# A change to a kernel

A Trainium2 kernel in raw Bass. Each change is traced through the code before it is run; then its result is given, and at the end why.

## The inputs

The reference program's inputs, by name, type and shape:

~~~text
x: float32 [64, 64, 512]
cond_2048: float32 [64, 512]
L0_cond_W_emb: float32 [512, 1024]
L0_cond_b_emb: float32 [1024]
L0_cond_g_norm: float32 [512]
L0_cond_W_qkv: float32 [512, 1536]
L0_cond_g_q: float32 [32]
L0_cond_g_k: float32 [32]
L0_cond_W_out: float32 [512, 512]
L2_cond_W_ih: float32 [512, 1536]
L2_cond_W_hh: float32 [512, 1536]
L2_cond_b_ih: float32 [1536]
L2_cond_b_hh: float32 [1536]
L3_cond_coupling: float32 [512, 512]
L3_cond_bias: float32 [512]
~~~

## The kernel

This version passes the check below. Parts that the changes do not touch are left out, as marked.

~~~python
from contextlib import ExitStack
import concourse.bass as bass
from concourse import mybir
ALU = mybir.AluOpType
ACT = mybir.ActivationFunctionType
AX = mybir.AxisListType
F32 = mybir.dt.float32
F16 = mybir.dt.float16
I32 = mybir.dt.int32
WS = 64.0
PART = 128
EPS = 1e-6
HEADS = 16
DT, EPSILON, ALPHA, BETA, CLAMP = 0.01, 0.08, 0.7, 0.8, 20.0
class Pair:
    def __init__(self, n, half, u):
        self.n, self.half, self.u = n, half, u
        self.before = half - 1 if u == 0 else half
    def later(self, d, count):
        n = self.n + d
        return None if isinstance(n, int) and n >= count else n
def need(eng, sem, value):
    if isinstance(value, int) and value <= 0:
        return
    eng.wait_ge(sem, value)
def program(nc, x, cond, W_emb, b_emb, g_norm, W_qkv, g_q, g_k, W_out, W_ih, W_hh, b_ih, b_hh,
            coupling, bias, out, rows_dram):
    B, T, D = x.shape
    KC = D // PART
    G3 = W_ih.shape[1]
# ... lines 31 to 34 left out
    with ExitStack() as ctx:
        def sb(name, shape, dt=F32, stack=ctx):
            return stack.enter_context(nc.sbuf_tensor(name, shape, dt))
        def sem(name, stack=ctx):
            return stack.enter_context(nc.semaphore(name))
# ... lines 40 to 73 stand in the diff
    gq = sb("gq", [PART, 2])
    ix = sb("ix", [B, D])
    iint = sb("iint", [B, D], I32)
    ir = sb("ir", [B, D])
    igt = sb("igt", [B, D])
    i0 = sb("i0", [B, D])
    i0h = sb("i0h", [B, D], F16)
    w1 = sb("w1", [B, D])
# ... lines 82 to 106 stand in the diff
                                pattern=[[-1, PART]], channel_multiplier=1).then_inc(consts, 1)
        nc.gpsimd.iota(lidx[:, :, :], pattern=[[-1, 2], [PART, KC]], base=0, channel_multiplier=1,
# ... lines 109 to 114 stand in the diff
            act.dma_start(bemb[:, :], b_emb.rearrange("(c p) -> p c", p=PART)).then_inc(small_in, 16)
            act.dma_start(gnorm[:, :], g_norm.rearrange("(c p) -> p c", p=PART)).then_inc(small_in, 16)
            for n, g in enumerate((g_q, g_k)):
                for q in range(PART // DH):
# ... lines 119 to 129 stand in the diff
        v = nc.vector
        dve.wait_ge(cond_in, 16)
        v.tensor_scalar(ix[:, :], condtok[:, :], 1.0, 0.5, ALU.add, ALU.mult).then_inc(grid_step, 1)
        dve.wait_ge(grid_step, 1)
        v.tensor_scalar(ix[:, :], ix[:, :], float(D - 1), 0.0, ALU.mult, ALU.max).then_inc(grid_step, 1)
        dve.wait_ge(grid_step, 2)
        v.tensor_scalar(ix[:, :], ix[:, :], float(D - 1), None, ALU.min).then_inc(grid_step, 1)
        dve.wait_ge(grid_step, 3)
        v.tensor_copy(iint[:, :], ix[:, :]).then_inc(grid_step, 1)
        dve.wait_ge(grid_step, 4)
        v.tensor_copy(ir[:, :], iint[:, :]).then_inc(grid_step, 1)
        dve.wait_ge(grid_step, 5)
        v.tensor_tensor(igt[:, :], ir[:, :], ix[:, :], ALU.is_gt).then_inc(grid_step, 1)
        dve.wait_ge(grid_step, 6)
        v.tensor_tensor(i0[:, :], ir[:, :], igt[:, :], ALU.subtract).then_inc(grid_step, 1)
        dve.wait_ge(grid_step, 7)
        v.tensor_copy(i0h[:, :], i0[:, :]).then_inc(rows_ready, 1)
        v.tensor_tensor(w1[:, :], ix[:, :], i0[:, :], ALU.subtract).then_inc(w1_ready, 1)
# ... lines 148 to 159 stand in the diff
        for c in range(KC):
            v.tensor_scalar(modA[:, c, :], psE[:, c, :], bemb[:, c:c + 1], 1.0, ALU.add, ALU.add).then_inc(mod_step, 1)
            v.tensor_scalar(modB[:, c, :], psE[:, KC + c, :], bemb[:, KC + c:KC + c + 1], None, ALU.add)
# ... lines 163 to 173 stand in the diff
        pe.wait_ge(cond_in, 16)
        for c in range(KC):
            last = nc.tensor.transpose(psC[:, c, :], condtok[:, c * PART:(c + 1) * PART], ident[0:B, 0:B])
        last.then_inc(cond_T, 1)
        pe.wait_ge(w1_ready, 1)
        for c in range(KC):
            last = nc.tensor.transpose(psW[:, c, :], w1[:, c * PART:(c + 1) * PART], ident[0:B, 0:B])
        last.then_inc(w1_T, 1)
        pe.wait_ge(cond_kept, 1)
        pe.wait_ge(wemb_in, 16)
        for m in range(2 * KC):
            for c in range(KC):
# ... lines 186 to 209 stand in the diff
    qkT = sb("qkT", [PART, 2, 2, KC, PART], F16)
    S = sb("S", [PART, HEADS, T])
    mx = sb("mx", [PART, 4, 4])
    den = sb("den", [PART, HEADS])
    rden = sb("rden", [PART, HEADS])
    PT = sb("PT", [PART, 2, HEADS // 2, PART], F16)
    oT = sb("oT", [PART, 2, KC, PART], F16)
    x1 = sb("x1", [PART, 2, KC, 2, T], F16)
# ... lines 218 to 224 stand in the diff
    psS = ps("psS", [PART, 4, D])
    psO = ps("psO", [PART, KC, PART])
    psL = [psQ[:, b, :].rearrange("p (v c t) -> p v c t", v=2, c=KC) for b in range(2)]
    psP = psQ[:, 2, :].rearrange("p (c b t) -> p c b t", c=KC, b=2)
    def turned(j):
        return psS[:, j, :].rearrange("p (c n) -> p c n", c=KC)
    x_in = [sem(f"x_in{u}") for u in range(2)]
    rows_in = [sem(f"rows_in{u}") for u in range(2)]
    ssx_done, ms_done, rs_step, y_done = sem("ssx_done"), sem("ms_done"), sem("rs_step"), sem("y_done")
    xy_T, xT_kept, xa_done, xb_done = sem("xy_T"), sem("xT_kept"), sem("xa_done"), sem("xb_done")
    xn_hi, xn_ready = sem("xn_hi"), sem("xn_ready")
    qkv_done, sq_done, ssq_done, qn_done = sem("qkv_done"), sem("sq_done"), sem("ssq_done"), sem("qn_done")
    v_hi, v_ready = sem("v_hi"), sem("v_ready")
    qk_T, qk_hi, qk_ready = sem("qk_T"), sem("qk_hi"), sem("qk_ready")
    sc_done, mx_done, sub_done, exp_done = sem("sc_done"), sem("mx_done"), sem("sub_done"), sem("exp_done")
    den_done, rden_done, p_done = sem("den_done"), sem("rden_done"), sem("p_done")
    p_T, pt_hi, pt_ready = sem("p_T"), sem("pt_hi"), sem("pt_ready")
    mix_done, o_hi, o_ready = sem("mix_done"), sem("o_hi"), sem("o_ready")
# ... lines 243 to 249 stand in the diff
        def at(i):
            def pair(d):
                n = i + d
# ... lines 253 to 267 stand in the diff
            need(sp, xy_T, p.n - 1)
            sp.dma_start(xtok[p.u][:, :], x_rows(p)).then_inc(x_in[p.u], 16)
        def x_rows(p):
            return x[bass.ds(p.n * 2, 2), :, :].rearrange("b t d -> (b t) d")
        def load_rows(p):
            for b in range(2):
# ... lines 274 to 284 stand in the diff
        def settled():
            pool.sem_inc(passed, 1)
# ... lines 287 to 297 stand in the diff
                .then_inc(p_done, 1)
        def low_x1(p):
            pool.wait_ge(x1_hi, p.n * 2 + 2)
            need(pool, samp_done, p.n * 2)
            for b in range(2):
                last = settled().tensor_tensor(x1[:, 1, :, b, :], XR[:, :, :, bass.ds(p.n * 2 + b, 1)].rearrange("p t c a -> p c (t a)"),
                                       x1[:, 0, :, b, :], ALU.subtract)
# ... lines 305 to 320 stand in the diff
                add_taps(p, 0)
            if p := pair(-1):
                norm_p(p)
            if p := pair(-3):
                add_taps(p, 1)
            if p := pair(-2):
                low_x1(p)
            if p := pair(2):
                shift_x(p)
        run(pool, slot)
    @block.scalar
    def _(act):
        def a(out, in_, f=ACT.Copy, **k):
            return nc.scalar.activation(out, in_, f, **k)
# ... lines 335 to 346 stand in the diff
            a(sq[:, n, :], psQ[:, n, :], ACT.Square).then_inc(sq_done, 1)
        def high_v(p):
            act.wait_ge(qkv_done, p.n * 3 + 3)
            need(act, mix_done, p.n - 1)
            for b in range(2):
                for r in range(2):
                    src = psQ[b * T:(b + 1) * T, 2, :].rearrange("p (j r d) -> p j r d", r=2, d=DH)[:, :, r, :]
                    a(Vbd[p.u][r * T:(r + 1) * T, b, 0, :, r * DH:(r + 1) * DH], src).then_inc(v_hi, 1)
# ... lines 355 to 363 left out
        def high_o(p):
            act.wait_ge(mix_done, p.n + 1)
            need(act, proj_done, p.n)
            a(oT[:, 0, :, :], psO[:, :, :]).then_inc(o_hi, 1)
        def high_x1(p):
            act.wait_ge(x1_done, p.n * 2 + 2)
            need(act, samp_done, p.n * 2)
            for b in range(2):
                a(x1[:, 0, :, b, :], XR[:, :, :, bass.ds(p.n * 2 + b, 1)].rearrange("p t c a -> p c (t a)")).then_inc(x1_hi, 1)
        def keep_xT(p):
            act.wait_ge(xy_T, p.n + 1)
            for b in range(2):
                last = a(XR[:, :, :, bass.ds(p.n * 2 + b, 1)].rearrange("p t c a -> p c (t a)"),
                         psS[:, 2, :].rearrange("p (c b t) -> p c b t", c=KC, b=2)[:, :, b, :])
            last.then_inc(xT_kept, 1)
# ... lines 379 to 386 stand in the diff
                high_p(p)
            if p := pair(2):
                squares_x(p)
            if p := pair(0):
                squares_qk(p, 1)
            if p := pair(-1):
# ... lines 393 to 408 stand in the diff
        v = nc.vector
        STEPS = 11
        LOWS = (4, 6)
        EARLY = 4
        def low_qk(p, n):
            dve.wait_ge(qk_hi, p.n * 2 + n + 1)
            need(dve, sc_done, p.n)
            if n == 0:
                v.scalar_tensor_tensor(out=qkT[:, 1, 0, :, :], in0=turned(0), scalar=gqk[:, 0:1],
                                       in1=qkT[:, 0, 0, :, :], op0=ALU.mult, op1=ALU.subtract)
            else:
                v.tensor_tensor(qkT[:, 1, 1, :, :], turned(1), qkT[:, 0, 1, :, :], ALU.subtract).then_inc(qk_ready, 1)
        def scale_x(p):
            dve.wait_ge(rs_step, p.n * STEPS + STEPS)
# ... lines 423 to 428 stand in the diff
                need(dve, samp_done, p.n * 2 + b - 1)
            t, c = k // KC, k % KC
            e = v.tensor_scalar(E[b][:, t, c, :], rows[b][:, :], lidx[:, t, c:c + 1], None, ALU.is_equal)
            if k == 2 * KC - 1:
                e.then_inc(e_built, 1)
        def means(n, qk, x):
            if x:
                dve.wait_ge(ssx_done, x.n + 1)
                last = v.tensor_scalar(ms[:, X], ss[:, X], 1.0 / D, EPS, ALU.mult, ALU.add)
            if qk:
                dve.wait_ge(ssq_done, qk.n * 2 + 2)
# ... lines 440 to 457 left out
        def sums_qk(p, n):
            dve.wait_ge(sq_done, p.n * 2 + n + 1)
            v.tensor_reduce(ss[:, n * HEADS:(n + 1) * HEADS], sq[:, n, :].rearrange("p (h d) -> p h d", d=DH), AX.X, ALU.add)\
                .then_inc(ssq_done, 1)
# ... lines 462 to 476 left out
        def low_p(p):
            for h in range(2):
                dve.wait_ge(pt_hi, p.n * 2 + h + 1)
                hi, lo = (PT[:, i, 4 * h:4 * h + 4, :].rearrange("p (r j) n -> p r (j n)", r=2) for i in range(2))
                last = v.tensor_tensor(lo, psS[:, 2 * h:2 * h + 2, 256:512], hi, ALU.subtract)
            last.then_inc(pt_ready, 1)
        def subtract_max(p):
            sc = psS[:, :, 0:256].rearrange("p r (c k) -> p r c k", c=4)
            dve.wait_ge(sc_done, p.n + 1)
            v.tensor_reduce(mx[:, :, :], sc, AX.X, ALU.max).then_inc(mx_done, 1)
            dve.wait_ge(mx_done, p.n + 1)
            need(dve, p_T, p.n)
            v.tensor_tensor(S[:, :, :].rearrange("p (c r) k -> p r c k", r=4), sc,
# ... lines 490 to 496 stand in the diff
                            ALU.mult).then_inc(um_done, 1)
        def sum_p(p):
            dve.wait_ge(exp_done, p.n + 1)
            v.tensor_reduce(den[:, :], S[:, :, :], AX.X, ALU.add).then_inc(den_done, 1)
# ... lines 501 to 503 left out
        def low_o(p):
            dve.wait_ge(o_hi, p.n + 1)
            v.tensor_tensor(oT[:, 1, :, :], psO[:, :, :], oT[:, 0, :, :], ALU.subtract).then_inc(o_ready, 1)
        def residual(p):
            dve.wait_ge(proj_done, p.n + 1)
            dve.wait_ge(xT_kept, p.n + 1)
            for b in range(2):
                r = XR[:, :, :, bass.ds(p.n * 2 + b, 1)].rearrange("p t c a -> p c (t a)")
                v.scalar_tensor_tensor(out=r, in0=psP[:, :, b, :], scalar=1.0 / (WS * WS), in1=r,
# ... lines 513 to 523 stand in the diff
            for k in range(EARLY):
                if tap:
                    build_tap(tap, 1, k)
            if qk:
                sums_qk(qk, 0)
            if p := pair(-2):
                low_p(p)
            if qk:
                sums_qk(qk, 1)
            if x or qk:
                means(n, qk, x)
            for k in range(STEPS):
                if tap and k + EARLY < 2 * KC:
                    build_tap(tap, 1, k + EARLY)
                if x or qk:
                    rsqrt_step(n, cols, k)
                if (p := pair(-1)) and k in LOWS:
                    low_qk(p, LOWS.index(k))
            if qk:
                scale_qk(qk)
            if x:
                scale_x(x)
            if p := pair(-2):
# ... lines 547 to 552 stand in the diff
                weigh_taps(tap, 0)
            if p := pair(-1):
# ... lines 555 to 560 stand in the diff
            if x:
# ... lines 562 to 567 stand in the diff
        mm = nc.tensor.matmul
        TERMS = ((0, 0), (0, 1), (1, 0))
        def turn_qk(p):
# ... lines 571 to 574 left out
            for n in range(2):
                for c in range(KC):
                    last = nc.tensor.transpose(turned(n)[:, c, :], qn[:, n, c * PART:(c + 1) * PART], ident[:, :])
            last.then_inc(qk_T, 1)
# ... lines 579 to 584 stand in the diff
            elif n == 1:
                need(pe, qn_done, p.n * 2)
# ... lines 587 to 594 left out
            last.then_inc(qkv_done, 1)
# ... lines 596 to 660 left out
        def turn_x(p):
# ... lines 662 to 666 left out
            need(pe, xa_done, p.n)
            for n, src in ((2, xtok[p.u]), (3, yt[p.u])):
# ... lines 669 to 675 stand in the diff
                turn_p(p)
            if p := pair(0):
                project(p, 1)
            if p := pair(-1):
                turn_qk(p)
            if p := pair(-2):
                mix(p)
            if p := pair(0):
                project(p, 2)
            if p := pair(-1):
                scores(p)
            if p := pair(-3):
                sample(p, 0)
                sample(p, 1)
            if p := pair(-2):
# ... lines 691 to 701 stand in the diff
    def sb(name, shape, dt=F32, stack=ctx):
# ... lines 703 to 780 stand in the diff
    xs = sb("xs", [PART, 2, KC, B], F16)
    hs = sb("hs", [PART, 2, KC, B], F16)
    Hf = two("Hf", F)
    rz = sb("rz", [PART, 3, KC, B])
# ... lines 785 to 804 left out
    S = {n: sem("s_" + n) for n in names.split()}
    out_sent = [sem(f"out_sent{u}") for u in range(2)]
    block = ctx.enter_context(nc.Block())
# ... lines 808 to 824 left out
    def _(pe):
# ... lines 826 to 843 left out
        def gi(n, u, half):
# ... lines 845 to 850 left out
            else:
                gate_products(u, Wih, xs, 1, range(GC // 2, GC)).then_inc(S["gi_done"], 1)
        def gh(n, u, half):
# ... lines 854 to 856 left out
            else:
                gate_products(u, Whh, hs, 0, range(GC // 2, 2 * KC)).then_inc(S["rz_done"], 1)
                gate_products(u, Whh, hs, 0, range(2 * KC, GC)).then_inc(S["gn_done"], 1)
# ... lines 860 to 894 left out
    def _(act):
        def a(out, in_, f=ACT.Copy, **k):
            return nc.scalar.activation(out, in_, f, **k)
# ... lines 898 to 900 left out
        def sigmoids(n, u):
# ... lines 902 to 904 left out
            a(rz[:, 0:2, :, :], psRZ[u][:, :, :, :], ACT.Sigmoid, scale=1.0 / WS).then_inc(S["rz_sig"], 1)
            need(act, S["nz_done"], n)
            a(rz[:, 2, :, :], psRZ[u][:, 1, :, :], ACT.Sigmoid, scale=-1.0 / WS).then_inc(S["sig_done"], 1)
        def tanh_n(n):
            act.wait_ge(S["bn_done"], n + 1)
            need(act, S["nz_done"], n)
            a(nn[:, :, :], bn[:, :, :], ACT.Tanh, scale=1.0 / WS).then_inc(S["nn_done"], 1)
# ... lines 912 to 915 left out
        def stage(t, s):
# ... lines 917 to 926 left out
            a(sqs[s % 2][:, :, :], q[:, :, :], ACT.Square).then_inc(S["sq_done"], 1)
        def first():
            high_xs(0)
            a(hs[:, 0, :, :], condT[:, :, :]).then_inc(S["hs_hi"], 1)
            a(Qs[0][:, :, :], condT[:, :, :]).then_inc(S["Q_done"], 1)
# ... lines 932 to 936 left out
        def with_bias(n, u):
            need(act, S["Dr_done"], n - 1)
            act.sem_inc(S["act_passed"], 1)
            for c in range(KC):
                last = a(xbias[u][:, c, :], XR[:, bass.ds(n, 1), c, :].rearrange("p a b -> p (a b)"), ACT.Identity,
                         bias=biasT[:, c:c + 1])
            last.then_inc(S["xbias_done"], 1)
        def step(t):
# ... lines 945 to 947 left out
            a(Zp[:, :, :], Ps[t.u][:, :, :], ACT.Identity, scale=-BETA, bias=alphas[:, 0:1]).then_inc(S["Z_done"], 1)
# ... lines 949 to 952 left out
            a(Gs[:, :, :], Gd[:, :, :], scale=DT / 6).then_inc(S["Gs_done"], 1)
# ... lines 954 to 965 left out
    def _(dve):
# ... lines 967 to 969 left out
        def gate_n(n, u):
            dve.wait_ge(S["rz_sig"], n + 1)
            dve.wait_ge(S["gn_done"], n + 1)
            v.tensor_tensor(an[:, :, :], psN[u][:, 0, :, :], rz[:, 0, :, :], ALU.mult).then_inc(S["an_done"], 1)
            dve.wait_ge(S["an_done"], n + 1)
            need(dve, S["nn_done"], n)
            v.tensor_tensor(bn[:, :, :], psN[u][:, 1, :, :], an[:, :, :], ALU.add).then_inc(S["bn_done"], 1)
        def new_h(n, u):
            dve.wait_ge(S["nn_done"], n + 1)
            dve.wait_ge(S["sig_done"], n + 1)
            v.tensor_tensor(dn[:, :, :], rz[:, 2, :, :], nn[:, :, :], ALU.mult).then_inc(S["nz_done"], 1)
# ... lines 981 to 985 left out
            v.tensor_tensor(Hf[u][:, :, :], dn[:, :, :], en[:, :, :], ALU.add).then_inc(S["h_done"], 1)
        def low_t(t, s):
            dve.wait_ge(S["th_done"], t.n * 4 + s + 1)
            v.tensor_tensor(ts_[:, 1, :, :], th[:, :, :], ts_[:, 0, :, :], ALU.subtract).then_inc(S["ts_ready"], 1)
        def cubic(t, s, q):
            dve.wait_ge(S["sq_done"], t.n * 4 + s + 1)
            v.scalar_tensor_tensor(out=flat(ws[s % 2][:, :, :]), in0=flat(sqs[s % 2][:, :, :]), scalar=-3.0, in1=flat(q[:, :, :]),
                                   op0=ALU.add, op1=ALU.mult).then_inc(S["w_done"], 1)
# ... lines 994 to 1000 left out
        def step(t):
# ... lines 1002 to 1014 left out
            stt(q2, psF[:, 0, :, :], H1 / WS, rs[0]).then_inc(S["q_done"], 1)
# ... lines 1016 to 1031 left out
            stt(q3, psF[:, 1, :, :], H1 / WS, rs[1]).then_inc(S["q_done"], 1)
# ... lines 1033 to 1049 left out
            stt(q4, psF[:, 0, :, :], H2 / WS, rs[0]).then_inc(S["q_done"], 1)
# ... lines 1051 to 1070 left out
            stt(qp, psF[:, 1, :, :], DT / 6 / WS, rs[1]).then_inc(S["qp_done"], 1)
# ... lines 1072 to 1084 left out
    def _(pool):
        def settled():
            pool.sem_inc(S["passed"], 1)
            return nc.gpsimd
        def tt(out, in0, in1, op=ALU.add):
            return settled().tensor_tensor(flat(out), flat(in0), flat(in1), op)
        def low_xs(n):
            pool.wait_ge(S["xs_hi"], n + 1)
            settled().tensor_tensor(xs[:, 1, :, :].rearrange("p c b -> p (c b)"), xr(n), xs[:, 0, :, :].rearrange("p c b -> p (c b)"),
                            ALU.subtract).then_inc(S["xs_ready"], 1)
# ... lines 1095 to 1159 left out
    def _(sp):
        def step(t):
            sp.wait_ge(S["ot_done"], t.n + 1)
            for q in range(4):
                for h in range(2):
                    dst = out[h * 32:(h + 1) * 32, bass.ds(t.n, 1), :].rearrange("b a (c q f) -> b (a c) q f", q=4, f=32)[:, :, q, :]
                    src = ot[t.u][q * 32:(q + 1) * 32, :, :].rearrange("p c (h f) -> p c h f", h=2)[:, :, h, :]
                    sp.dma_start(dst, src).then_inc(out_sent[t.u], 16)
        run(sp, lambda: None, step)
        for s in out_sent:
            sp.wait_ge(s, (T // 2) * 8 * 16)
_INS = ["x", "cond_2048", "L0_cond_W_emb", "L0_cond_b_emb", "L0_cond_g_norm", "L0_cond_W_qkv", "L0_cond_g_q", "L0_cond_g_k",
        "L0_cond_W_out", "L2_cond_W_ih", "L2_cond_W_hh", "L2_cond_b_ih", "L2_cond_b_hh", "L3_cond_coupling", "L3_cond_bias"]
def kernel(**inputs):
# ... lines 1174 to 1182 left out
    shape = inputs["x"].shape
    out = nc.dram_tensor("out", shape, F32, kind="ExternalOutput").ap()
    rows = nc.dram_tensor("rows_dram", (shape[0], shape[2]), F16, kind="Internal").ap()
# ... lines 1186 to 1188 left out
~~~

## The check

Each version is built for the chip and then run in the instruction-level simulator with its race detector on. The run must end, and the outputs must be finite and agree with the reference within bounds. A version can fail by a data race, a semaphore race, a deadlock, NaN or inf, wrong values, a read of memory that it has not written, or a refusal by the build. The simulator fills memory that was never written with NaN and refuses most reads of bytes that still belong to an earlier tile.

## Change 1, to the kernel above

~~~diff
--- before.py
+++ after.py
@@ -40,34 +40,42 @@
         XR = sb("XR", [PART, T, KC, B])
         condT = sb("condT", [PART, KC, B])
         ident = sb("ident", [PART, PART])
+        Wx = sb("Wx", [PART, 2, KC, G3], F16)
+        later = dict(
+            Wih=Wx, Whh=sb("Whh", [PART, 2, KC, G3], F16), Cp=sb("Cp", [PART, 2, KC, D], F16),
+            brow=sb("brow", [PART, G3 + D], F16),
+            ones=sb("ones", [PART, B], F16), biasT=sb("biasT", [PART, KC]), alphas=sb("alphas", [PART, 1]))
         with ExitStack() as attn:
             keep = dict(
-                Wqkv=sb("Wqkv", [PART, 2, KC, G3], F16, attn), Wo=sb("Wo", [PART, 2, KC, D], F16, attn),
+                Wqkv=Wx, Wo=sb("Wo", [PART, 2, KC, D], F16, attn),
                 modA=sb("modA", [PART, KC, B], F32, attn), modB=sb("modB", [PART, KC, B], F32, attn),
                 WT=sb("WT", [PART, 2, KC, B], F32, attn), lidx=sb("lidx", [PART, 2, KC], F32, attn),
                 gqk=sb("gqk", [PART, 1], F32, attn),
                 Vbd=[sb(f"Vbd{u}", [PART, 2, 2, HEADS // 2, 64], F16, attn) for u in range(2)])
             with ExitStack() as s:
-                setup(nc, s, XR, condT, ident, keep, cond, W_emb, b_emb, g_norm, W_qkv, g_q, g_k, W_out, rows_dram)
+                setup(nc, s, XR, condT, ident, keep, later, cond, W_emb, b_emb, g_norm, W_qkv, g_q, g_k, b_ih, b_hh, bias, rows_dram)
             with ExitStack() as s:
-                attention_and_sampling(nc, s, XR, ident, keep, x, rows_dram)
+                attention_and_sampling(nc, s, XR, ident, keep, later, x, rows_dram, W_out, coupling, W_hh, W_ih)
         with ExitStack() as s:
-            recurrences(nc, s, XR, condT, ident, W_ih, W_hh, b_ih, b_hh, coupling, bias, out)
-def setup(nc, ctx, XR, condT, ident, keep, cond, W_emb, b_emb, g_norm, W_qkv, g_q, g_k, W_out, rows_dram):
+            recurrences(nc, s, XR, condT, later, out)
+def setup(nc, ctx, XR, condT, ident, keep, later, cond, W_emb, b_emb, g_norm, W_qkv, g_q, g_k, b_ih, b_hh, bias, rows_dram):
     B, D = cond.shape
     KC = D // PART
     G3 = W_qkv.shape[1]
     DH = g_q.shape[0]
-    Wqkv, Wo, modA, modB = keep["Wqkv"], keep["Wo"], keep["modA"], keep["modB"]
+    Wqkv, modA, modB = keep["Wqkv"], keep["modA"], keep["modB"]
     WT, lidx, gqk, Vbd = keep["WT"], keep["lidx"], keep["gqk"], keep["Vbd"]
+    brow, ones, biasT, alphas = later["brow"], later["ones"], later["biasT"], later["alphas"]
     def sb(name, shape, dt=F32):
         return ctx.enter_context(nc.sbuf_tensor(name, shape, dt))
     def sem(name):
         return ctx.enter_context(nc.semaphore(name))
     room = XR[:, :, :, :].rearrange("p t c b -> p (t c b)")
     wq32 = room[:, 0:KC * G3].rearrange("p (c n) -> p c n", c=KC)
-    wo32 = room[:, KC * G3:KC * (G3 + D)].rearrange("p (c n) -> p c n", c=KC)
-    we32 = room[:, KC * (G3 + D):KC * (G3 + 3 * D)].rearrange("p (c n) -> p c n", c=KC)
+    we32 = room[:, KC * G3:KC * (G3 + 2 * D)].rearrange("p (c n) -> p c n", c=KC)
+    brow32 = sb("brow32", [1, G3 + D])
+    bhh32 = sb("bhh32", [1, G3])
+    brow_lo = sb("brow_lo", [1, G3 + D], F16)
     condtok = sb("condtok", [B, D])
     bemb = sb("bemb", [PART, 2 * KC])
     gnorm = sb("gnorm", [PART, KC])
@@ -82,25 +90,32 @@
     psC = ctx.enter_context(nc.psum_tensor("psC", [PART, KC, B], F32))
     psW = ctx.enter_context(nc.psum_tensor("psW", [PART, KC, B], F32))
     psE = ctx.enter_context(nc.psum_tensor("psE", [PART, 2 * KC, B], F32))
-    cond_in, small_in, wemb_in, wqkv_in, wo_in = (sem(n) for n in ("cond_in", "small_in", "wemb_in", "wqkv_in", "wo_in"))
+    cond_in, small_in, wemb_in, bias_in = (sem(n) for n in ("cond_in", "small_in", "wemb_in", "bias_in"))
+    wqkv_in = [sem(f"wqkv_in{c}") for c in range(KC)]
+    zeros, sum_done, brow_done = sem("zeros"), sem("sum_done"), sem("brow_done")
     rows_out = sem("rows_out")
     consts = sem("consts")
     grid_step = sem("grid_step")
     rows_ready, w1_ready = sem("rows_ready"), sem("w1_ready")
     cond_T, cond_kept, w1_T, emb_done = sem("cond_T"), sem("cond_kept"), sem("w1_T"), sem("emb_done")
-    wo_plus, hi_done, mod_step, fold = sem("wo_plus"), sem("hi_done"), sem("mod_step"), sem("fold")
+    hi_done, mod_step = sem("hi_done"), sem("mod_step")
     block = ctx.enter_context(nc.Block())
     @block.sync
     def _(sp):
         sp.dma_start(condtok[:, :], cond).then_inc(cond_in, 16)
         sp.dma_start(we32, W_emb.rearrange("(c p) n -> p c n", p=PART)).then_inc(wemb_in, 16)
-        sp.dma_start(wo32, W_out.rearrange("(c p) n -> p c n", p=PART)).then_inc(wo_in, 16)
-        sp.dma_start(wq32, W_qkv.rearrange("(c p) n -> p c n", p=PART)).then_inc(wqkv_in, 16)
+        for c in range(KC):
+            sp.dma_start(wq32[:, c, :], W_qkv[c * PART:(c + 1) * PART, :]).then_inc(wqkv_in[c], 16)
         sp.wait_ge(rows_ready, 1)
         sp.dma_start(rows_dram, i0h[:, :]).then_inc(rows_out, 16)
         sp.wait_ge(rows_out, 16)
     @block.gpsimd
     def _(pool):
+        pool.dma_start(brow32[:, 0:G3], b_ih.rearrange("(a n) -> a n", a=1)).then_inc(bias_in, 16)
+        pool.dma_start(bhh32[:, :], b_hh.rearrange("(a n) -> a n", a=1)).then_inc(bias_in, 16)
+        pool.dma_start(brow32[:, G3:G3 + D], b_hh[2 * D:3 * D].rearrange("(a n) -> a n", a=1)).then_inc(bias_in, 16)
+        with nc.allow_non_contiguous_dma("a small vector, laid along the partitions"):
+            pool.dma_start(biasT[:, :], bias.rearrange("(c p) -> p c", p=PART)).then_inc(bias_in, 16)
         nc.gpsimd.memset(ident[:, :], 0.0).then_inc(consts, 1)
         pool.wait_ge(consts, 1)
         nc.gpsimd.affine_select(out=ident[:, :], in_=ident[:, :], compare_op=ALU.not_equal, fill=1.0, base=0,
@@ -109,6 +124,9 @@
                        allow_small_or_imprecise_dtypes=True).then_inc(consts, 1)
         for v in Vbd:
             nc.gpsimd.memset(v[:, :, :, :, :], 0.0).then_inc(consts, 1)
+        nc.gpsimd.memset(brow[:, :], 0.0).then_inc(zeros, 1)
+        nc.gpsimd.memset(ones[:, :], 1.0)
+        nc.gpsimd.memset(alphas[:, :], ALPHA)
     @block.scalar
     def _(act):
         with nc.allow_non_contiguous_dma("small vectors, laid along the partitions"):
@@ -119,11 +137,11 @@
                     act.dma_start(gq[q * DH:(q + 1) * DH, n:n + 1], g.rearrange("(p a) -> p a", a=1)).then_inc(small_in, 16)
         act.wait_ge(cond_T, 1)
         nc.scalar.activation(condT[:, :, :], psC[:, :, :], ACT.Copy).then_inc(cond_kept, 1)
-        act.wait_ge(wo_plus, 1)
+        act.wait_ge(sum_done, 1)
+        act.wait_ge(zeros, 1)
+        nc.scalar.activation(brow[0:1, :], brow32[:, :], ACT.Copy, scale=WS).then_inc(brow_done, 1)
         for c in range(KC):
-            nc.scalar.activation(Wo[:, 0, c, :], wo32[:, c, :], ACT.Copy, scale=WS).then_inc(hi_done, 1)
-        act.wait_ge(wqkv_in, 16)
-        for c in range(KC):
+            act.wait_ge(wqkv_in[c], 16)
             nc.scalar.activation(Wqkv[:, 0, c, :], wq32[:, c, :], ACT.Copy, scale=WS).then_inc(hi_done, 1)
     @block.vector
     def _(dve):
@@ -148,12 +166,13 @@
         dve.wait_ge(w1_T, 1)
         v.tensor_copy(WT[:, 1, :, :], psW[:, :, :])
         v.tensor_scalar(WT[:, 0, :, :], psW[:, :, :], -1.0, 1.0, ALU.mult, ALU.add)
-        dve.wait_ge(consts, 2)
-        dve.wait_ge(wo_in, 16)
-        for c in range(KC):
-            d = wo32[:, c, c * PART:(c + 1) * PART]
-            last = v.tensor_tensor(d, d, ident[:, :], ALU.add)
-        last.then_inc(wo_plus, 1)
+        dve.wait_ge(bias_in, 64)
+        v.tensor_tensor(brow32[:, 0:2 * D], brow32[:, 0:2 * D], bhh32[:, 0:2 * D], ALU.add).then_inc(sum_done, 1)
+        dve.wait_ge(brow_done, 1)
+        v.scalar_tensor_tensor(out=brow_lo[:, :], in0=brow32[:, :], scalar=WS, in1=brow[0:1, :],
+                               op0=ALU.mult, op1=ALU.subtract).then_inc(brow_done, 1)
+        dve.wait_ge(brow_done, 2)
+        v.tensor_copy(brow[32:33, :], brow_lo[:, :])
         dve.wait_ge(small_in, 16 * (2 + 2 * (PART // DH)))
         v.tensor_scalar(gqk[:, :], gq[:, 0:1], gq[:, 1:2], float(DH) ** -0.5, ALU.mult, ALU.mult)
         dve.wait_ge(emb_done, 1)
@@ -163,11 +182,10 @@
         dve.wait_ge(mod_step, KC)
         for c in range(KC):
             v.tensor_scalar(modA[:, c, :], modA[:, c, :], gnorm[:, c:c + 1], None, ALU.mult)
-        for n, (pair, w32) in enumerate(((Wo, wo32), (Wqkv, wq32))):
-            for c in range(KC):
-                dve.wait_ge(hi_done, n * KC + c + 1)
-                v.scalar_tensor_tensor(out=pair[:, 1, c, :], in0=w32[:, c, :], scalar=WS, in1=pair[:, 0, c, :],
-                                       op0=ALU.mult, op1=ALU.subtract)
+        for c in range(KC):
+            dve.wait_ge(hi_done, c + 1)
+            v.scalar_tensor_tensor(out=Wqkv[:, 1, c, :], in0=wq32[:, c, :], scalar=WS, in1=Wqkv[:, 0, c, :],
+                                   op0=ALU.mult, op1=ALU.subtract)
     @block.tensor
     def _(pe):
         pe.wait_ge(consts, 2)
@@ -186,24 +204,26 @@
                 last = nc.tensor.matmul(psE[:, m, :], we32[:, c, m * PART:(m + 1) * PART], condT[:, c, :],
                                         start=(c == 0), stop=(c == KC - 1))
         last.then_inc(emb_done, 1)
-def attention_and_sampling(nc, ctx, XR, ident, keep, x, rows_dram):
+def attention_and_sampling(nc, ctx, XR, ident, keep, later, x, rows_dram, W_out, coupling, W_hh, W_ih):
     B, T, D = x.shape
     KC = D // PART
+    G3 = W_ih.shape[1]
     DH = D // HEADS
     NP = B // 2
+    Whh, Cp, Wih = later["Whh"], later["Cp"], later["Wih"]
     Wqkv, Wo, modA, modB = keep["Wqkv"], keep["Wo"], keep["modA"], keep["modB"]
     WT, lidx, gqk, Vbd = keep["WT"], keep["lidx"], keep["gqk"], keep["Vbd"]
     def sb(name, shape, dt=F32):
         return ctx.enter_context(nc.sbuf_tensor(name, shape, dt))
     def sem(name):
         return ctx.enter_context(nc.semaphore(name))
-    xtok = [sb(f"xtok{u}", [PART, D]) for u in range(2)]
-    sqx = sb("sqx", [PART, D])
-    yt = [sb(f"yt{u}", [PART, D]) for u in range(2)]
-    xa = sb("xa", [PART, KC, 2, T])
-    xb = sb("xb", [PART, KC, 2, T])
-    xn = [sb(f"xn{u}", [PART, 2, KC, PART], F16) for u in range(2)]
-    sq = sb("sq", [PART, 2, D])
+    front = sb("front", [PART, 9, D])
+    xtok = [front[:, u, :] for u in range(2)]
+    yt = [front[:, 2 + u, :] for u in range(2)]
+    xa = front[:, 4, :].rearrange("p (c b t) -> p c b t", c=KC, b=2)
+    sq = front[:, 5:7, :]
+    xn = [front[:, 7 + u, :].bitcast(F16).rearrange("p (i c n) -> p i c n", i=2, c=KC) for u in range(2)]
+    wih32 = [front[:, 3 * j:3 * j + 3, :].rearrange("p a n -> p (a n)") for j in range(3)]
     QK, X = slice(0, 2 * HEADS), slice(2 * HEADS, 2 * HEADS + 1)
     ss, ms, rs, rt = (sb(n, [PART, 2 * HEADS + 1]) for n in ("ss", "ms", "rs", "rt"))
     qn = sb("qn", [PART, 2, D])
@@ -218,7 +238,8 @@
     rows = [sb(f"rows{u}", [PART, D], F16) for u in range(2)]
     E = [sb(f"E{u}", [PART, 2, KC, D], F16) for u in range(2)]
     um = [sb(f"um{u}", [PART, 2, KC, T]) for u in range(2)]
-    us = [sb(f"us{u}", [PART, KC, T]) for u in range(2)]
+    room = [E[u][:, :, :, :].rearrange("p t c n -> p (t c n)").bitcast(F32) for u in range(2)]
+    wo32, cp32 = (r.rearrange("p (c n) -> p c n", c=KC) for r in room)
     def ps(name, shape):
         return ctx.enter_context(nc.psum_tensor(name, shape, F32))
     psQ = ps("psQ", [PART, 3, D])
@@ -243,7 +264,16 @@
     proj_done, x1_done, x1_hi, x1_ready = sem("proj_done"), sem("x1_done"), sem("x1_hi"), sem("x1_ready")
     e_built, samp_done, um_done, us_done, x2_done = (sem(n) for n in ("e_built", "samp_done", "um_done", "us_done", "x2_done"))
     passed = sem("passed")
+    room_in = [sem(f"room_in{u}") for u in range(2)]
+    wo_plus, wo_hi, wo_lo, cT_done, cp_hi, cp_lo, whh_hi, whh_lo, wih_hi, wih_lo = (
+        sem(n) for n in ("wo_plus", "wo_hi", "wo_lo", "cT_done", "cp_hi", "cp_lo", "whh_hi", "whh_lo", "wih_hi", "wih_lo"))
+    wih_in = [sem(f"wih_in{j}") for j in range(3)]
     block = ctx.enter_context(nc.Block())
+    def turned_coupling(c):
+        return (psS[:, 0, :], psS[:, 1, :], psO[:, :, :].rearrange("p c n -> p (c n)"), psQ[:, 2, :])[c]
+    WHH = {0: (0,), 1: (1, 2), 2: (3,)}
+    LOAD_WHH = {0: (0, 1), 1: (2,), 2: (3,)}
+    WIH = {NP: (0, 1), NP + 1: (2, 3)}
     FIRST, LAST = -2, NP + 3
     LOOP0, NLOOP = 4, (NP - 3 - 4) // 2
     def run(eng, slot):
@@ -253,15 +283,15 @@
                 return Pair(n, n // 2, n % 2) if 0 <= n < NP else None
             return pair
         for i in range(FIRST, LOOP0):
-            slot(at(i))
+            slot(at(i), i)
         with eng.Fori(0, NLOOP) as it:
             for j in range(2):
                 def pair(d, j=j):
                     c = LOOP0 + j + d
                     return Pair(it * 2 + c, it + c // 2, c % 2)
-                slot(pair)
+                slot(pair, None)
         for i in range(LOOP0 + 2 * NLOOP, LAST):
-            slot(at(i))
+            slot(at(i), i)
     @block.sync
     def _(sp):
         def load_x(p):
@@ -274,11 +304,37 @@
                 need(sp, e_built, p.n * 2 + b - 1)
                 sp.dma_start(rows[b][:, :], rows_dram[bass.ds(p.n * 2 + b, 1), :].rearrange("a n -> (a n)")
                              .partition_broadcast(PART)).then_inc(rows_in[b], 16)
-        def slot(pair):
+        def load_whh(c):
+            if c == 0:
+                sp.wait_ge(cT_done, KC)
+            elif c == 1:
+                sp.wait_ge(wo_lo, 1)
+            else:
+                sp.wait_ge(whh_lo, c - 1)
+            sp.dma_start(room[1 - c % 2][:, 0:G3], W_hh[c * PART:(c + 1) * PART, :]).then_inc(room_in[1 - c % 2], 16)
+        def load_wih(c):
+            if c == 0:
+                sp.wait_ge(qkv_done, NP * 3)
+                sp.wait_ge(ssq_done, NP * 2)
+                sp.wait_ge(xy_T, NP)
+                sp.wait_ge(xn_ready, NP)
+            if c == 3:
+                sp.wait_ge(wih_lo, 1)
+            sp.dma_start(wih32[c % 3], W_ih[c * PART:(c + 1) * PART, :]).then_inc(wih_in[c % 3], 16)
+        def slot(pair, i):
             if p := pair(2):
                 load_x(p)
+            if i == FIRST:
+                sp.dma_start(cp32, coupling.rearrange("(c p) n -> p c n", p=PART)).then_inc(room_in[1], 16)
+                sp.dma_start(wo32, W_out.rearrange("(c p) n -> p c n", p=PART)).then_inc(room_in[0], 16)
             if p := pair(-2):
                 load_rows(p)
+            if i in LOAD_WHH:
+                for c in LOAD_WHH[i]:
+                    load_whh(c)
+            if i == NP:
+                for c in range(KC):
+                    load_wih(c)
         run(sp, slot)
     @block.gpsimd
     def _(pool):
@@ -287,11 +343,11 @@
             return nc.gpsimd
         def add_taps(p, b):
             pool.wait_ge(um_done, p.n * 2 + b + 1)
-            need(pool, x2_done, p.n * 2 + b - 1)
-            settled().tensor_tensor(us[b][:, :, :], um[b][:, 0, :, :], um[b][:, 1, :, :], ALU.add).then_inc(us_done, 1)
+            us = um[b][:, 0, :, :]
+            settled().tensor_tensor(us, us, um[b][:, 1, :, :], ALU.add).then_inc(us_done, 1)
             pool.wait_ge(us_done, p.n * 2 + b + 1)
             r = XR[:, :, :, bass.ds(p.n * 2 + b, 1)].rearrange("p t c a -> p c (t a)")
-            settled().tensor_tensor(r, r, us[b][:, :, :], ALU.add).then_inc(x2_done, 1)
+            settled().tensor_tensor(r, r, us, ALU.add).then_inc(x2_done, 1)
         def norm_p(p):
             pool.wait_ge(rden_done, p.n + 1)
             settled().tensor_tensor(S[:, :, :], S[:, :, :], rden[:, :].unsqueeze(2).broadcast_to([PART, HEADS, T]), ALU.mult)\
@@ -305,16 +361,14 @@
             last.then_inc(x1_ready, 1)
         def shift_x(p):
             pool.wait_ge(xa_done, p.n + 1)
-            need(pool, xn_hi, p.n)
-            need(pool, xn_ready, p.n)
-            settled().tensor_tensor(xb[:, :, :, :], xa[:, :, :, :],
+            settled().tensor_tensor(xa[:, :, :, :], xa[:, :, :, :],
                             modB[:, :, bass.ds(p.n * 2, 2)].unsqueeze(3).broadcast_to([PART, KC, 2, T]), ALU.add)\
                 .then_inc(xb_done, 1)
         def low_x(p):
             pool.wait_ge(xn_hi, p.n + 1)
-            settled().tensor_tensor(xn[p.u][:, 1, :, :], xb[:, :, :, :].rearrange("p c b t -> p c (b t)"), xn[p.u][:, 0, :, :],
+            settled().tensor_tensor(xn[p.u][:, 1, :, :], xa[:, :, :, :].rearrange("p c b t -> p c (b t)"), xn[p.u][:, 0, :, :],
                             ALU.subtract).then_inc(xn_ready, 1)
-        def slot(pair):
+        def slot(pair, i):
             if p := pair(1):
                 low_x(p)
             if p := pair(-3):
@@ -335,12 +389,16 @@
         def squares_x(p):
             act.wait_ge(x_in[p.u], p.half * 16 + 16)
             need(act, ms_done, p.n)
-            a(sqx[:, :], xtok[p.u][:, :], ACT.Square, accum_out=ss[:, X]).then_inc(ssx_done, 1)
+            need(act, xy_T, p.n - 1)
+            a(yt[p.u][:, :], xtok[p.u][:, :], ACT.Square, accum_out=ss[:, X]).then_inc(ssx_done, 1)
         def high_qk(p):
             act.wait_ge(qk_T, p.n + 1)
             need(act, sc_done, p.n)
             a(qkT[:, 0, 0, :, :], turned(0), scale=gqk[:, 0:1]).then_inc(qk_hi, 1)
             a(qkT[:, 0, 1, :, :], turned(1)).then_inc(qk_hi, 1)
+        def high_wih(c):
+            act.wait_ge(wih_in[c % 3], 16 if c < 3 else 32)
+            a(Wih[:, 0, c, :], wih32[c % 3], scale=WS).then_inc(wih_hi, 1)
         def squares_qk(p, n):
             act.wait_ge(qkv_done, p.n * 3 + n + 1)
             need(act, ssq_done, p.n * 2 + n - 1)
@@ -379,8 +437,8 @@
         def high_x(p):
             act.wait_ge(xb_done, p.n + 1)
             need(act, qkv_done, (p.n - 1) * 3)
-            a(xn[p.u][:, 0, :, :], xb[:, :, :, :].rearrange("p c b t -> p c (b t)")).then_inc(xn_hi, 1)
-        def slot(pair):
+            a(xn[p.u][:, 0, :, :], xa[:, :, :, :].rearrange("p c b t -> p c (b t)")).then_inc(xn_hi, 1)
+        def slot(pair, i):
             if p := pair(0):
                 squares_qk(p, 0)
             if p := pair(-2):
@@ -393,16 +451,34 @@
                 high_qk(p)
             if p := pair(1):
                 high_x(p)
+            if i == NP:
+                high_wih(0)
+            if i == NP + 1:
+                high_wih(2)
             if p := pair(-2):
                 high_o(p)
             if p := pair(0):
                 high_v(p)
             if p := pair(-1):
                 exps(p)
+            if i == NP:
+                high_wih(1)
+            if i == NP + 1:
+                high_wih(3)
             if p := pair(2):
                 keep_xT(p)
             if p := pair(-2):
                 high_x1(p)
+            if i == -1:
+                for c in range(KC):
+                    act.wait_ge(cT_done, c + 1)
+                    a(Cp[:, 0, c, :], turned_coupling(c), scale=WS).then_inc(cp_hi, 1)
+            if i == 0:
+                act.wait_ge(wo_plus, 1)
+                a(Wo[:, 0, :, :], wo32, scale=WS).then_inc(wo_hi, 1)
+            for c in WHH.get(i, ()):
+                act.wait_ge(room_in[1 - c % 2], 32 if c < 2 else 48)
+                a(Whh[:, 0, c, :], room[1 - c % 2][:, 0:G3], scale=WS).then_inc(whh_hi, 1)
         run(act, slot)
     @block.vector
     def _(dve):
@@ -423,6 +499,10 @@
             dve.wait_ge(x_in[p.u], p.half * 16 + 16)
             need(dve, xy_T, p.n - 1)
             v.tensor_scalar(yt[p.u][:, :], xtok[p.u][:, :], rs[:, X], None, ALU.mult).then_inc(y_done, 1)
+        def low_w(w, c, w32, hi, done):
+            dve.wait_ge(hi, c + 1)
+            v.scalar_tensor_tensor(out=w[:, 1, c, :], in0=w32, scalar=WS, in1=w[:, 0, c, :],
+                                   op0=ALU.mult, op1=ALU.subtract).then_inc(done, 1)
         def build_tap(p, b, k):
             if k == 0:
                 dve.wait_ge(rows_in[b], p.n * 16 + 16)
@@ -490,7 +570,7 @@
                             mx[:, :, :].unsqueeze(3).broadcast_to([PART, 4, 4, T]), ALU.subtract).then_inc(sub_done, 1)
         def weigh_taps(p, b):
             dve.wait_ge(samp_done, p.n * 2 + b + 1)
-            need(dve, us_done, p.n * 2 + b - 1)
+            need(dve, x2_done, p.n * 2 + b - 1)
             v.tensor_tensor(um[b][:, :, :, :].rearrange("p v c t -> p (v c) t"),
                             psL[b].rearrange("p v c t -> p (v c) t"),
                             WT[:, :, :, bass.ds(p.n * 2 + b, 1)].rearrange("p v c a -> p (v c) a").broadcast_to([PART, 2 * KC, T]),
@@ -513,11 +593,11 @@
                                        op0=ALU.mult, op1=ALU.add).then_inc(x1_done, 1)
         def modulate(p):
             dve.wait_ge(xy_T, p.n + 1)
-            need(dve, xb_done, p.n)
+            need(dve, xn_ready, p.n)
             v.tensor_tensor(xa[:, :, :, :], psS[:, 3, :].rearrange("p (c b t) -> p c b t", c=KC, b=2),
                             modA[:, :, bass.ds(p.n * 2, 2)].unsqueeze(3).broadcast_to([PART, KC, 2, T]), ALU.mult)\
                 .then_inc(xa_done, 1)
-        def slot(pair):
+        def slot(pair, i):
             x, qk, tap = pair(2), pair(0), pair(-3)
             n = x.n if x else qk.n + 2 if qk else None
             cols = slice(QK.start if qk else X.start, X.stop if x else QK.stop)
@@ -547,6 +627,8 @@
                 low_o(p)
             if qk:
                 low_v(qk)
+            if i in WIH:
+                low_w(Wih, WIH[i][0], wih32[WIH[i][0] % 3], wih_hi, wih_lo)
             if p := pair(-1):
                 subtract_max(p)
             if tap:
@@ -555,6 +637,11 @@
                 sum_p(p)
             if tap:
                 weigh_taps(tap, 1)
+            if i in WIH:
+                low_w(Wih, WIH[i][1], wih32[WIH[i][1] % 3], wih_hi, wih_lo)
+            for c in WHH.get(i, ()):
+                if i == 2:
+                    low_w(Whh, c, room[1 - c % 2][:, 0:G3], whh_hi, whh_lo)
             if p := pair(-2):
                 for k in range(2 * KC):
                     build_tap(p, 0, k)
@@ -562,6 +649,23 @@
                 modulate(x)
             if p := pair(-2):
                 residual(p)
+            if i == -1:
+                for c in range(KC):
+                    dve.wait_ge(cp_hi, c + 1)
+                    v.scalar_tensor_tensor(out=Cp[:, 1, c, :], in0=turned_coupling(c), scalar=WS, in1=Cp[:, 0, c, :],
+                                           op0=ALU.mult, op1=ALU.subtract).then_inc(cp_lo, 1)
+                dve.wait_ge(room_in[0], 16)
+                for c in range(KC):
+                    d = wo32[:, c, c * PART:(c + 1) * PART]
+                    last = v.tensor_tensor(d, d, ident[:, :], ALU.add)
+                last.then_inc(wo_plus, 1)
+            if i == 0:
+                dve.wait_ge(wo_hi, 1)
+                v.scalar_tensor_tensor(out=Wo[:, 1, :, :], in0=wo32, scalar=WS, in1=Wo[:, 0, :, :],
+                                       op0=ALU.mult, op1=ALU.subtract).then_inc(wo_lo, 1)
+            if i in (0, 1):
+                for c in WHH[i]:
+                    low_w(Whh, c, room[1 - c % 2][:, 0:G3], whh_hi, whh_lo)
         run(dve, slot)
     @block.tensor
     def _(pe):
@@ -579,6 +683,8 @@
         def project(p, n):
             if n == 0:
                 pe.wait_ge(xn_ready, p.n + 1)
+            if n == 2 and isinstance(p.n, int) and p.n == 0:
+                pe.wait_ge(cp_lo, KC)
             if n == 0:
                 need(pe, qn_done, p.n * 2 - 1)
                 need(pe, um_done, p.n * 2 - 7)
@@ -669,7 +775,7 @@
                 for c in range(KC):
                     last = nc.tensor.transpose(turned(n)[:, c, :], src[:, c * PART:(c + 1) * PART], ident[:, :])
             last.then_inc(xy_T, 1)
-        def slot(pair):
+        def slot(pair, i):
             if p := pair(0):
                 project(p, 0)
             if p := pair(-2):
@@ -691,11 +797,18 @@
                 proj(p)
             if p := pair(2):
                 turn_x(p)
+            if i == -1:
+                pe.wait_ge(room_in[1], 16)
+                for c in range(KC):
+                    for n in range(KC):
+                        last = nc.tensor.transpose(turned_coupling(c)[:, n * PART:(n + 1) * PART],
+                                                   cp32[:, n, c * PART:(c + 1) * PART], ident[:, :])
+                    last.then_inc(cT_done, 1)
         run(pe, slot)
-def recurrences(nc, ctx, XR, condT, ident, W_ih, W_hh, b_ih, b_hh, coupling, bias, out):
+def recurrences(nc, ctx, XR, condT, later, out):
     B, T, D = out.shape
     KC = D // PART
-    G3 = W_ih.shape[1]
+    G3 = 3 * D
     GC = G3 // PART
     H2, H1 = DT, DT / 2
     K1, K2 = H1 * EPSILON, H2 * EPSILON
@@ -703,78 +816,7 @@
         return stack.enter_context(nc.sbuf_tensor(name, shape, dt))
     def sem(name, stack=ctx):
         return stack.enter_context(nc.semaphore(name))
-    Wih = sb("Wih", [PART, 2, KC, G3], F16)
-    Whh = sb("Whh", [PART, 2, KC, G3], F16)
-    Cp = sb("Cp", [PART, 2, KC, D], F16)
-    brow = sb("brow", [PART, G3 + D], F16)
-    ones = sb("ones", [PART, B], F16)
-    biasT = sb("biasT", [PART, KC])
-    alphas = sb("alphas", [PART, 1])
-    with ExitStack() as s:
-        wih32 = sb("wih32", [PART, KC, G3], F32, s)
-        whh32 = sb("whh32", [PART, KC, G3], F32, s)
-        cp32 = sb("cp32", [PART, KC, D], F32, s)
-        brow32 = sb("brow32", [1, G3 + D], F32, s)
-        bhh32 = sb("bhh32", [1, G3], F32, s)
-        brow_lo = sb("brow_lo", [1, G3 + D], F16, s)
-        psC = [s.enter_context(nc.psum_tensor(f"psC{c}", [PART, D], F32)) for c in range(KC)]
-        w_in = [sem(f"w_in{n}", s) for n in range(3)]
-        bias_in, zeros, sum_done, cT_done, hi_done, brow_done = (
-            sem(n, s) for n in ("bias_in", "zeros", "sum_done", "cT_done", "hi_done2", "brow_done"))
-        block = s.enter_context(nc.Block())
-        @block.sync
-        def _(sp):
-            sp.dma_start(cp32[:, :, :], coupling.rearrange("(c p) n -> p c n", p=PART)).then_inc(w_in[0], 16)
-            sp.dma_start(wih32[:, :, :], W_ih.rearrange("(c p) n -> p c n", p=PART)).then_inc(w_in[1], 16)
-            sp.dma_start(whh32[:, :, :], W_hh.rearrange("(c p) n -> p c n", p=PART)).then_inc(w_in[2], 16)
-        @block.gpsimd
-        def _(pool):
-            nc.gpsimd.memset(brow[:, :], 0.0).then_inc(zeros, 1)
-            nc.gpsimd.memset(ones[:, :], 1.0)
-            nc.gpsimd.memset(alphas[:, :], ALPHA)
-        @block.scalar
-        def _(act):
-            act.dma_start(brow32[:, 0:G3], b_ih.rearrange("(a n) -> a n", a=1)).then_inc(bias_in, 16)
-            act.dma_start(bhh32[:, :], b_hh.rearrange("(a n) -> a n", a=1)).then_inc(bias_in, 16)
-            act.dma_start(brow32[:, G3:G3 + D], b_hh[2 * D:3 * D].rearrange("(a n) -> a n", a=1)).then_inc(bias_in, 16)
-            with nc.allow_non_contiguous_dma("a small vector, laid along the partitions"):
-                act.dma_start(biasT[:, :], bias.rearrange("(c p) -> p c", p=PART)).then_inc(bias_in, 16)
-            act.wait_ge(sum_done, 1)
-            act.wait_ge(zeros, 1)
-            nc.scalar.activation(brow[0:1, :], brow32[:, :], ACT.Copy, scale=WS).then_inc(brow_done, 1)
-            for c in range(KC):
-                act.wait_ge(cT_done, c + 1)
-                nc.scalar.activation(Cp[:, 0, c, :], psC[c][:, :], ACT.Copy, scale=WS).then_inc(hi_done, 1)
-            for n, (w, w32) in enumerate(((Wih, wih32), (Whh, whh32))):
-                act.wait_ge(w_in[n + 1], 16)
-                for c in range(KC):
-                    nc.scalar.activation(w[:, 0, c, :], w32[:, c, :], ACT.Copy, scale=WS).then_inc(hi_done, 1)
-        @block.vector
-        def _(dve):
-            v = nc.vector
-            dve.wait_ge(bias_in, 64)
-            v.tensor_tensor(brow32[:, 0:2 * D], brow32[:, 0:2 * D], bhh32[:, 0:2 * D], ALU.add).then_inc(sum_done, 1)
-            dve.wait_ge(brow_done, 1)
-            v.scalar_tensor_tensor(out=brow_lo[:, :], in0=brow32[:, :], scalar=WS, in1=brow[0:1, :],
-                                   op0=ALU.mult, op1=ALU.subtract).then_inc(brow_done, 1)
-            dve.wait_ge(brow_done, 2)
-            v.tensor_copy(brow[32:33, :], brow_lo[:, :])
-            for c in range(KC):
-                dve.wait_ge(hi_done, c + 1)
-                v.scalar_tensor_tensor(out=Cp[:, 1, c, :], in0=psC[c][:, :], scalar=WS, in1=Cp[:, 0, c, :],
-                                       op0=ALU.mult, op1=ALU.subtract)
-            for n, (w, w32) in enumerate(((Wih, wih32), (Whh, whh32))):
-                for c in range(KC):
-                    dve.wait_ge(hi_done, (n + 1) * KC + c + 1)
-                    v.scalar_tensor_tensor(out=w[:, 1, c, :], in0=w32[:, c, :], scalar=WS, in1=w[:, 0, c, :],
-                                           op0=ALU.mult, op1=ALU.subtract)
-        @block.tensor
-        def _(pe):
-            pe.wait_ge(w_in[0], 16)
-            for c in range(KC):
-                for n in range(KC):
-                    last = nc.tensor.transpose(psC[c][:, n * PART:(n + 1) * PART], cp32[:, n, c * PART:(c + 1) * PART], ident[:, :])
-                last.then_inc(cT_done, 1)
+    Wih, Whh, Cp, brow, ones, biasT, alphas = (later[n] for n in ("Wih", "Whh", "Cp", "brow", "ones", "biasT", "alphas"))
     def two(name, shape, dt=F32):
         return [sb(f"{name}{u}", shape, dt) for u in range(2)]
     F = [PART, KC, B]
~~~

### Trace

1. Hunks in order.
   - Top level: Wx becomes both Wih and Wqkv. Whh, Cp, brow, ones, biasT and alphas are allocated outside the attention stack.
   - Setup: W_out staging goes. we32 moves inside XR. wqkv_in becomes four semaphores. The bias row is built here. DVE drops the ident wait and the Wo work.
   - Attention buffers: `front` packs xtok, yt, xa, sq and xn, with wih32 over all nine rows. `room` views E as fp32. xb, sqx and us go.
   - SP: loads of coupling, W_out, W_hh and W_ih per slot.
   - Pool: taps and shift done in place.
   - ACT, DVE, PE: Cp in slot -1, Wo in slot 0, Whh in slots 0 to 2, Wih in slots NP and NP+1.
   - Recurrences: the preparation block goes.

2. Space. The shapes fit D=512, KC=4, G3=1536, T=64, B=64, NP=32. Outer bytes: XR 65536, condT 1024, ident 512, Wx 24576, Whh 24576, Cp 8192, brow 4096, ones+biasT+alphas 148, giving 128660. With Wo 8192, modA/modB 2048, WT 2048, lidx+gqk 36 and Vbd 8192 it is 149176. Attention adds front 18432, statistics 528, qn 4096, qkT 4096, S 4096, mx/den/rden 192, PT 4096, oT 2048, x1 2048, rows 2048, E 16384 and um 4096. The total is 211336. The Trainium skill's SBUF page gives about 208 KiB usable. The margin is about 1,500 bytes, and rounding small tensors to 32 bytes costs under 200. It fits.

3. Setup bias row. Four Pool DMAs raise bias_in to 64, and DVE waits 64. ACT waits `sum_done` and `zeros`, DVE waits brow_done 1, then 2. ACT reaches this after cond_T, which does not depend on the DVE bias work. we32 ends at 4*(1536+1024)=10240 of XR's 16384 elements. Each Wqkv chunk c waits its own wqkv_in[c] and DVE waits hi_done c+1. DVE no longer reads ident here, so the dropped `consts` wait is not missed.

4. In-place xa. modulate(p) waits `need(dve, xn_ready, p.n)`. xn_ready for p-1 follows xn_hi and hence every read of xa. shift_x waits xa_done, high_x waits xb_done, low_x waits xn_hi. At i=-1, modulate(1) needs xn_ready 1 from low_x(0), which needs xn_hi 1 from ACT's high_x(0), which needs shift_x(0) of slot -2. No loop there.

5. um in place. Sample m waits x2_done at m-1, which covers index m-2, the same buffer. For p=5, b=0 that is 9, reached by add_taps(4,0) a slot earlier. Ordered.

6. squares_x writes yt as scratch. `need(act, xy_T, p.n - 1)` covers turn_x(p-2), the last reader of that yt, and scale_x follows through ssx_done. Ordered.

7. Coupling, slot -1. PE writes psS 0, psS 1, psO and psQ 2. ACT reads bank c after cT_done c+1, DVE after cp_hi c+1, so their banks differ at any moment. project(0,2) waits `cp_lo` KC before overwriting psQ 2, and that same PE wait precedes turn_qk(0) and mix(0). Closed.

8. Wo, slots -1 and 0. DVE adds ident, then wo_plus. ACT in slot 0 writes hi, and DVE writes lo and increments wo_lo. proj(0) is in slot 2, behind low_o(0) on the same in-order DVE. The PE's own lines for proj are left out.

9. Whh loads. room_in[1] gets 16 (cp), 32 (whh 0), 48 (whh 2). room_in[0] gets 16 (wo), 32 (whh 1), 48 (whh 3). ACT waits 32 for c<2, else 48, which agrees. Slot 0: SP waits cT_done 4, then wo_lo 1. ACT does c=0, whh_hi=1, and DVE low gives whh_lo=1. Slot 1: ACT does c=1 and c=2 (SP's whh_lo 1 wait is met from slot 0), whh_hi=3. DVE processes both at its slot's end, whh_lo=3. No blockage so far.

10. Slot 2 differs: the DVE's low_w moves forward, under `if i == 2:`, ahead of `build_tap(p, 0, k)`, since that overwrites E[0], the same bytes as room[0]. Does the ACT order move with it? DVE at i=2: the loop over WHH[2]=(3,) calls low_w with c=3, which does `dve.wait_ge(hi, c + 1)`, so whh_hi must be 4. Only afterwards come the taps, modulate(4) and residual(0), because pair(-2) is p.n=0.

11. ACT at i=2: `keep_xT(p)` for p=4, then `high_x1(p)` for p=0, and only after those `for c in WHH.get(i, ()):` with c=3. high_x1 begins with `act.wait_ge(x1_done, p.n * 2 + 2)`, here x1_done at 2. Who increments x1_done? The printed site is residual, once for each b, and residual(0) sits in DVE slot 2 after the low_w wait. Slots below 2 have pair(-2) equal to None, so x1_done is 0.

12. Could whh_hi reach 4 otherwise? Its printed increments are one per chunk in ACT slots 0 (one), 1 (two) and 2 (one). The fourth is behind high_x1(0). So DVE waits for ACT's whh_hi 4, ACT waits for DVE's x1_done 2, and neither queue can pass its wait. No timing changes that, since both are program order on one sequencer.

13. Remaining places. load_wih(0) waits qkv_done 96, ssq_done 64, xy_T 32 and xn_ready 32, covering all nine rows of front and the Wqkv reads. wih_in[0] reaches 32 for c=3 after wih_lo 1. ACT's high_wih calls at slot 32 stand before and after exps, matching DVE's low_w positions, with no loop. The bitcast views have matching sizes: 512 fp32 to 1024 fp16, and 4096 fp16 to 2048 fp32.

14. Weighing. Space, the in-place buffers, the coupling banks and the Wih reuse all close. The certain fault is the crossed wait in slot 2, met on every schedule. No race found comes before it. The forecast is that ACT stops at x1_done≥2 and DVE at whh_hi≥4, and the run ends in a deadlock.

Verdict before the run: it deadlocks (chance of passing: 3 in 100).

### Result

The version deadlocked.

~~~text
DeadlockException: Deadlock detected!
simulate(): machine quiescent with 52 timeline(s) still parked — deadlock:
  core 0 I-1475: parked on SemWait { wait: SyncWait { sync_type: semaphore, id: 176, ant_name: Some("whh_hi"), wait_mode: sem_ge_imm, wait_value: Some(4), wait_reg: None }, receive_overhead_ns: 7 }
  core 0 I-244: parked on SemWait { wait: SyncWait { sync_type: semaphore, id: 162, ant_name: Some("e_built"), wait_mode: sem_ge_imm, wait_value: Some(1), wait_reg: None }, receive_overhead_ns: 0 }
  core 0 I-3025: parked on SemWait { wait: SyncWait { sync_type: semaphore, id: 132, ant_name: Some("xa_done"), wait_mode: sem_ge_imm, wait_value: Some(5), wait_reg: None }, receive_overhead_ns: 29 }
[cut]
~~~

## Trying a fix

Steps 10 to 12 found this fault. I-1475, parked on `whh_hi` at 4, is the DVE's `low_w` for chunk 3; `xa_done` at 5 is Pool's `shift_x(4)`, starved of `modulate(4)` behind it. The message is cut before any `x1_done` line.

~~~diff
--- before.py
+++ after.py
@@ -397,4 +397,7 @@
             a(qkT[:, 0, 0, :, :], turned(0), scale=gqk[:, 0:1]).then_inc(qk_hi, 1)
             a(qkT[:, 0, 1, :, :], turned(1)).then_inc(qk_hi, 1)
+        def high_whh(c):
+            act.wait_ge(room_in[1 - c % 2], 32 if c < 2 else 48)
+            a(Whh[:, 0, c, :], room[1 - c % 2][:, 0:G3], scale=WS).then_inc(whh_hi, 1)
         def high_wih(c):
             act.wait_ge(wih_in[c % 3], 16 if c < 3 else 32)
@@ -464,4 +467,7 @@
             if i == NP:
                 high_wih(1)
+            if i == 2:
+                for c in WHH[i]:
+                    high_whh(c)
             if i == NP + 1:
                 high_wih(3)
@@ -477,7 +483,7 @@
                 act.wait_ge(wo_plus, 1)
                 a(Wo[:, 0, :, :], wo32, scale=WS).then_inc(wo_hi, 1)
-            for c in WHH.get(i, ()):
-                act.wait_ge(room_in[1 - c % 2], 32 if c < 2 else 48)
-                a(Whh[:, 0, c, :], room[1 - c % 2][:, 0:G3], scale=WS).then_inc(whh_hi, 1)
+            if i in (0, 1):
+                for c in WHH[i]:
+                    high_whh(c)
         run(act, slot)
     @block.vector
~~~

In slot 2 ACT now converts chunk 3 after `exps(1)` and before `high_x1(0)`, so `whh_hi` reaches 4 without `x1_done`. Its load needs only `whh_lo` at 2, reached in slot 1, and `exps(1)` needs `subtract_max(1)`, which the DVE runs before `low_w`. Counts and space stay the same. The remaining risk is a race or a crossed wait beyond slot 2, in the taps or the `Wih` tail, that the deadlock hid. Chance of passing: 82 in 100.

The patched version failed with a data race.

~~~text
RaceCondition: Single-core race (core 0)
WRITE(E0) without proper synchronization with prior op READ(E0) which is DVE instruction #155, but this WRITE is only synchronized with DVE instructions through #153.
Prior Instruction I-1475 : DVE TensorScalarPtr wait:S[whh_hi]>=4 out=[dt.float16@Whh_set+10752:[[12288, 128], [1, 1536]]] in=[dt.float32@E0_set:[[2048, 128], [1, 1536]], 64, dt.float16@Whh_set+4608:[[12288, 128], [1, 1536]]] op0=AluOpType.mult reverse0=False op1=AluOpType.subtract reverse1=False apply_transpose=False is_tensor_scalar_addr=False is_scalar_tensor_tensor=True is_tensor_tensor_scan=False negate_second_output=False  update:S[whh_lo]++1
[cut]
~~~

### A second try, on top of the first

The first try removed the crossed wait: I-1475 now runs, and a race that the deadlock hid shows. I-1475 is the DVE's `low_w` of chunk 3. It reads `E0_set` as fp32, which is `room[0]`, and raises `whh_lo`. The later WRITE(E0) is cut from the message; by the code it is `build_tap(p, 0, k)` of pair 0 in the same slot. Change 1 put the two side by side on the DVE, and step 10 took their program order as enough. The check asks for a semaphore: the write is covered through DVE instruction 153, the read is 155. The repair waits for that read's own increment, `whh_lo` at 4, before the taps. The same wait covers chunk 2's read of `room[1]` before E[1] is built in slot 3.

~~~diff
--- before.py
+++ after.py
@@ -649,4 +649,5 @@
                 if i == 2:
                     low_w(Whh, c, room[1 - c % 2][:, 0:G3], whh_hi, whh_lo)
+                    dve.wait_ge(whh_lo, KC)
             if p := pair(-2):
                 for k in range(2 * KC):
~~~

`whh_lo` rises once per chunk: one in slot 0, two in slot 1, one in slot 2, so it reaches KC, which is 4, with the DVE's own instruction just ahead of the wait. No other engine is needed, so no loop arises, and no later increment can disturb the count. The E writes then follow every staged read. What remains is a race further on, chiefly where `wih32` overwrites `front`; the printed waits there appear to cover each reader. Chance of passing: 83 in 100.

The patched version passed the check.

The run bears out both repairs together: `whh_hi` reaches 4 and `whh_lo` orders the reuse of E. It was not run on a chip, and whether a chip needs that second wait is not shown. The first patch cures the deadlock and the two together keep the change, but chunk 3's conversion now precedes `keep_xT`. The `xa_done` line names no engine, and "Pool's `shift_x(4)`" is not supported: in slot 2 Pool stands first at `low_x1(0)`, which waits for `x1_hi` at 2, and `turn_x(5)` on the PE also waits for `xa_done` at 5. Only the missing `modulate(4)` is certain. Step 10 does not judge "program order as enough".

## Why change 1 failed

An in-order engine cannot pass a wait that only its own later work can release, directly or through another queue. Before the change no weight was prepared between the pairs, so no such wait crossed `residual`. The cycle follows from waits and program order, so a chip would hang too (not run). The second rule is the race detector's: here the write over bytes that the same engine had read needed a wait that covers that read, on its own increment or on one ordered after it.

The trace in hindsight. The forecast was right, and steps 10 to 12 decided it. The sums in step 2 recompute to 211336 bytes with about 1,500 to spare, and the patched version builds and keeps those buffers. Step 8 leaned on left-out lines for `proj`, and said so. The trace followed the reuse of `E[0]` in step 10 for its waits only, and did not ask whether the check wants a semaphore between two DVE instructions on the same bytes; the deadlock hid that race. The patched version keeps the in-place `xa` and `um`, the coupling banks and the Wih reuse of steps 4, 5, 7 and 13, and they raised no fault in the simulator as a whole, which proves none of them for a chip.

To carry over. When a producer and consumer pair is added to slots of two in-order engines and one half is moved earlier for one slot, check that the other half does not stay behind a wait which only the first engine's later work can meet. Where the move puts a read just ahead of a write to the same bytes, check also for a semaphore between the two, even on one engine.
